# A change to a kernel

A Trainium2 kernel in raw Bass. Each change is traced through the code before it is run; then its result is given, and at the end why.

## The inputs

From the reference program:

~~~python
kernel_name = 'mk_lm_tower_d1_tok_ids768_r4_d7879d'
~~~

The reference program's inputs, by name, type and shape:

~~~text
x: int32 [8, 256]
L0_tok_emb_table: float32 [50257, 64]
L0_tok_spos0: float32 [3, 64]
L0_tok_spos1: float32 [3, 64]
L0_attn_gamma_in: float32 [192]
L0_attn_beta_in: float32 [192]
L0_attn_W_in: float32 [192, 768]
L0_attn_conv_w: float32 [384, 3]
L0_attn_conv_b: float32 [384]
L0_attn_x_proj_w: float32 [2, 384, 44]
L0_attn_dt_w: float32 [2, 12, 384]
L0_attn_dt_b: float32 [2, 384]
L0_attn_A_log: float32 [2, 384, 16]
L0_attn_D_skip: float32 [2, 384]
L0_attn_merge_w: float32 [2]
L0_attn_gamma_out: float32 [384]
L0_attn_beta_out: float32 [384]
L0_attn_W_out: float32 [384, 192]
L0_ffn_router_w: float32 [8, 192]
L0_ffn_probe_w: float32 [24, 192]
L0_ffn_router_emb: float32 [8, 24]
L0_ffn_fatigue: float32 [8]
L0_ffn_energy: float32 [8]
L0_ffn_w_fast1: float32 [8, 192, 768]
L0_ffn_w_slow1: float32 [8, 192, 768]
L0_ffn_h_fast1: float32 [8, 192, 768]
L0_ffn_m_gate1: float32 [8]
L0_ffn_b1: float32 [8, 768]
L0_ffn_w_fast2: float32 [8, 768, 192]
L0_ffn_w_slow2: float32 [8, 768, 192]
L0_ffn_h_fast2: float32 [8, 768, 192]
L0_ffn_m_gate2: float32 [8]
L0_ffn_b2: float32 [8, 192]
~~~

## The kernel

This version passes the check below. Parts that the changes do not touch are left out, as marked.

~~~python
import concourse.bass as bass
from concourse import mybir
from contextlib import ExitStack
FP32 = mybir.dt.float32
BF16 = mybir.dt.bfloat16
I32 = mybir.dt.int32
U32 = mybir.dt.uint32
ALU = mybir.AluOpType
ACT = mybir.ActivationFunctionType
AX = mybir.AxisListType
P = 128
BATCH, SEQ = 8, 256
TOK = BATCH * SEQ
TILES = TOK // P
SUB = 64
NPOS = 3
C = 192
KT, KC = 2, C // 2
DI = 384
DB = DI // P
NS = 16
RANK = 12
GT = 512
NG = TOK // GT
TG = GT // P
SG = GT // SEQ
NQ, QN = 4, 4
E, H = 8, 768
HB = H // P
HT = TILES // 2
SP = 3
DR = 24
RC = E + DR + 1 + E
# ... lines 34 to 37 left out
PER_QUAD = 2 * DB
# ... lines 39 to 42 left out
GATE_W = 2 * TG * DI
class Steps:
    def __init__(self, eng, sem, base=0):
        self.eng, self.sem, self.base, self.n = eng, sem, base, 0
# ... lines 47 to 49 left out
    def wait(self):
        self.eng.wait_ge(self.sem, self.base + self.n)
    def then(self, ins):
        self(ins)
        self.wait()
def build(nc, tok, emb, spos, pos, chan, w_in, gb_in, xproj, dt_w, gb_out, w_out, merge, w_route, emb_t,
          energy, fatigue, gates12, b1, b2, wf1, ws1, hf1, wf2, ws2, hf2, gates_dram, b_rows, x_rows, y_rows, out):
    ctx = ExitStack()
    with ctx:
        def sb(name, shape, dt=FP32):
            return ctx.enter_context(nc.sbuf_tensor(name, shape, dt))
        def sem(name):
            return ctx.enter_context(nc.semaphore(name))
# ... lines 63 to 70 left out
        merge_sb = sb("merge_sb", [P, 2])
        w_route_sb = sb("w_route_sb", [KC, KT, RC])
# ... lines 73 to 76 left out
        b2_sb = sb("b2_sb", [E, C])
# ... lines 78 to 83 left out
        before = sb("before", [P, P])
# ... lines 85 to 93 left out
        resid = sb("resid", [P, TILES, C])
        stats = sb("stats", [P, TILES, 6])
        mv = sb("mv", [P, TILES, 2])
        rs = sb("rs", [P, TILES])
        mv2 = sb("mv2", [P, TILES, 2])
        rs2 = sb("rs2", [P, TILES])
# ... lines 100 to 104 left out
        gain_1 = sb("gain_1", [P, E])
# ... lines 106 to 108 left out
        arena = sb("arena", [P, ARENA])
        used = [0]
        def cut(shape, dt=FP32, parts=P):
            n = 1
            for s in shape:
                n *= s
            words = n if dt != BF16 else n // 2
            assert used[0] + words <= ARENA, used[0]
            v = arena[0:parts, used[0]:used[0] + words]
            used[0] += words
            if dt != FP32:
                v = v.bitcast(dt)
            if len(shape) == 2:
                v = v.rearrange("p (a b) -> p a b", b=shape[1])
            if len(shape) == 3:
                v = v.rearrange("p (a b c) -> p a b c", b=shape[1], c=shape[2])
            if len(shape) == 4:
                v = v.rearrange("p (a b c d) -> p a b c d", b=shape[1], c=shape[2], d=shape[3])
            return v
        u_all = [cut([DB, GT]) for _ in range(NG)]
        y_all = [m.rearrange("p a b -> p (a b)").rearrange("p (t d) -> p t d", d=DI) for m in u_all]
        temps = used[0]
        dt_all = [[cut([DB, GT]) for _ in range(2)] for _ in range(NG)]
        c_all = cut([NG, GT], BF16, parts=96)
# ... lines 133 to 137 left out
        dtu = [ln_flat[:, DB * GT * d:DB * GT * (d + 1)].rearrange("p (b t) -> p b t", b=DB) for d in range(2)]
        used[0] = temps
        conv = [cut([DB, GT]) for _ in range(2)]
        sz = [cut([TG, DI]) for _ in range(2)]
        gate_in = [cut([2, TG, DI]) for _ in range(2)]
        used[0] = fronts
        w_in_sb = cut([KT, 2 * DI], parts=KC)
# ... lines 145 to 152 stand in the diff
        rows = cut([TILES, SUB])
# ... lines 154 to 158 left out
        sel_r = cut([TILES, 2])
# ... lines 160 to 168 stand in the diff
        xn_t = [cut([KT, GT], parts=KC) for _ in range(2)]
        used[0] = 0
        slot_rows = cut([SLOTS, C])
# ... lines 172 to 177 left out
        w1 = cut([E, KT, H], parts=KC + 1)
# ... lines 179 to 184 left out
        routed = cut([TILES, RC])
        w_out_sb = cut([DB, C])
# ... lines 187 to 192 left out
        def y_back(g):
# ... lines 194 to 201 stand in the diff
        assert used[0] <= w2_at + E * HB * C
        x_g_t = [ln_flat[0:KC, KT * GT * i:KT * GT * (i + 1)].rearrange("p (k t) -> p k t", k=KT) for i in range(2)]
        h_pos = [ln_flat[:, H * i:H * i + H] for i in range(2)]
        h_t = [ln_flat[:, H * (2 + i):H * (3 + i)].rearrange("p (a b) -> p a b", b=P) for i in range(2)]
        gate_t = ln_flat[0:E, 0:TOK]
        by_et = [ln_flat[:, TOK + E * TILES * i:TOK + E * TILES * (i + 1)] for i in range(8)]
# ... lines 208 to 213 stand in the diff
        past_n = cut([SLOTS], parts=1)
        slot_expert = cut([SLOTS], I32, parts=1)
        cnt_i, cnt_s = (cut([E], I32) for _ in range(2))
# ... lines 217 to 223 left out
        ps = ctx.enter_context(nc.psum_tensor("ps", [P, 8, 512], FP32))
# ... lines 225 to 245 left out
        s_res = sem("resid_ready")
        s_nega = sem("decay_rate_exp_ready")
        s_xn = sem("xn_ready")
        s_xn_ps = sem("xn_transposed")
# ... lines 250 to 253 left out
        s_conv = sem("conv_ready")
        s_u = sem("u_ready")
        s_split = sem("bc_split_ready")
# ... lines 257 to 260 left out
        s_rc = sem("softplus_pos_corrected")
# ... lines 262 to 271 stand in the diff
        s_skip = sem("skip_diagonals_ready")
        s_w_out = sem("w_out_loaded")
        s_yv = sem("y_left_banks")
        s_added = sem("layer_output_added")
        s_ln2 = sem("expert_norm_variance_ready")
        s_rstd2 = sem("expert_norm_rstd_ready")
        s_rstd_y = sem("y_norm_rstd_ready")
        s_ln_y = sem("y_norm_variance_ready")
        s_x = sem("dtu_ready")
        s_c_ps = sem("c_broadcast_ready")
        s_decay = sem("decay_ready")
        s_in = sem("scan_input_ready")
        s_scan = sem("scan_done")
        s_mul = sem("c_multiplied")
        s_sum = sem("y_summed")
        s_yn = sem("y_normed")
        s_yt_ps = sem("y_transposed")
        s_yt = sem("y_t_ready")
        s_o_ps = sem("out_product")
        s_xg = sem("x_g_ready")
        s_xg_ps = sem("x_g_transposed")
        s_xg_t = sem("x_g_t_ready")
        s_r_ps = sem("router_product")
        s_r = sem("router_sums_kept")
# ... lines 296 to 298 left out
        s_ge = sem("gate_exp_ready")
# ... lines 300 to 306 stand in the diff
        s_w1 = sem("first_weights_ready")
        s_w2 = sem("second_weights_ready")
        s_bias = sem("bias_row_loaded")
        s_xs = [sem("expert_inputs_stored_0"), sem("expert_inputs_stored_1")]
# ... lines 311 to 332 left out
        s_rset = sem("router_setup_product")
# ... lines 334 to 340 stand in the diff
            eng.sem_inc(s_passed, 1)
        block = ctx.enter_context(nc.Block())
        @block.sync
        def _(sp):
            sp.dma_start(tok_sb[:], tok).then_inc(s_tok, 16)
            sp.dma_start(spos_sb.rearrange("p a b c -> p (a b c)"), spos.to_broadcast([P, 2 * NPOS * SUB])).then_inc(s_front, 16)
            sp.dma_start(pos_sb, pos).then_inc(s_front, 16)
            sp.wait_ge(s_setup_v, 1)
            loads = [(chan_sb[:], chan), (w_in_sb, w_in), (gb_in_sb[:], gb_in),
                     (dt_w_sb[0:RANK, :], dt_w[0]), (dt_w_sb[32:32 + RANK, :], dt_w[1]),
# ... lines 351 to 360 stand in the diff
                      (b2_sb[:], b2)]
            assert len(loads) == PAR_LOADS, len(loads)
            for dst, src in loads:
                sp.dma_start(dst, src).then_inc(s_par, 16)
            for g in range(NG):
                sp.wait_ge(s_gate_in, g + 1)
                sp.dma_start(gates_dram[g], gate_in[g % 2].rearrange("p a b c -> p (a b c)")).then_inc(s_gate_st[g % 2], 16)
            for g in range(NG):
# ... lines 369 to 388 stand in the diff
                    sp.dma_start(raw1[k], src[bass.ds(e, 1), :, :, :].rearrange("e p a b -> (e p) a b")).then_inc(s_raw1, 16)
            def load_second(e):
                for k, src in enumerate((wf2, ws2, hf2)):
                    sp.dma_start(raw2[k], src[bass.ds(e, 1), :, :, :].rearrange("e p a b -> (e p) a b")).then_inc(s_raw2, 16)
            sp.dma_start(w1[KC:KC + 1, 0:LATE, 1, :], b1[:, 0:LATE, :]).then_inc(s_bias, 16)
            load_first(0)
            load_second(0)
            with sp.Fori(1, E) as e:
                sp.wait_ge(s_w1, e)
                load_first(e)
                sp.wait_ge(s_w2, e)
                load_second(e)
            sp.wait_ge(s_o2, SLOTS)
            sp.wait_ge(s_scatter, 16 * SLOTS)
            for g in range(NG):
                sp.dma_start(y_back(g), y_rows[TOP * GT * g:TOP * GT * (g + 1), :].rearrange("(t p k) c -> p t (k c)", p=P, k=TOP)).then_inc(s_back[g], 16)
# ... lines 405 to 409 left out
        def _(pool):
# ... lines 411 to 446 left out
            for h in range(2):
                half = slice(HT * h, HT * (h + 1))
                pool.wait_ge(s_lnin, h + 1)
                g_.tensor_tensor(resid[:, half, :], resid[:, half, :], ln_in[:, half, :], ALU.add).then_inc(s_res, 1)
            pool.wait_ge(s_par, 16 * PAR_LOADS)
            for g in range(NG):
# ... lines 453 to 455 left out
                for i in range(2):
                    last = g_.tensor_tensor(gate_in[g % 2][:, i], sz[g % 2], gb_out_sb[:, i:i + 1, :].to_broadcast([P, TG, DI]), ALU.mult)
                last.then_inc(s_gate_in, 1)
# ... lines 459 to 464 stand in the diff
                        d, blk = divmod(k, DB)
                        if blk == 0:
                            pool.wait_ge(s_b_ld[d], 16 * G + 16)
                            pool.wait_ge(s_x, 2 * g + d + 1)
                        pool.wait_ge(s_mul, PER_QUAD * G + k + 1)
                        g_.tensor_tensor(state[blk], dtu[d][:, blk:blk + 1, :].to_broadcast([P, QN, GT]),
                                         b_bc[d], ALU.mult).then_inc(s_in, 1)
# ... lines 472 to 480 left out
            def gather(first, end):
# ... lines 482 to 487 stand in the diff
            for i in range(2):
                pool.wait_ge(s_xs[i], 16 * NG // 2)
            for b, (first, end) in enumerate(zip(BATCHES, BATCHES[1:])):
                gather(first, end)
                pool.wait_ge(s_gather, 16 * end)
                pool.sem_inc(s_slot_in, end - first)
# ... lines 494 to 501 left out
        @block.vector
# ... lines 503 to 509 stand in the diff
            def moments(src, t0, n, m, done):
                for t in range(n):
                    st(v.bn_stats(stats[:, t0 + t, :], src(t)))
                st.wait()
# ... lines 514 to 516 left out
            def newton(t0, n, m, root):
                var, r, a, b = m[:, t0:t0 + n, 1], root[:, t0:t0 + n], nt1[:, t0:t0 + n], nt2[:, t0:t0 + n]
                st.then(v.tensor_tensor(a, r, r, ALU.mult))
                st.then(v.scalar_tensor_tensor(b, var, EPS, a, ALU.add, ALU.mult))
                st.then(v.tensor_scalar(a, b, -0.5, 1.5, ALU.mult, ALU.add))
                st.then(v.tensor_tensor(r, r, a, ALU.mult))
# ... lines 523 to 551 left out
            def norm_twice(h):
                half = slice(HT * h, HT * (h + 1))
                dve.wait_ge(s_rstd, h + 1)
                newton(HT * h, HT, mv, rs)
                st.then(v.tensor_tensor(nt1[:, half], rs[:, half], rs[:, half], ALU.mult))
                v.tensor_tensor(mv2[:, half, 1], mv[:, half, 1], nt1[:, half], ALU.mult).then_inc(s_ln_in, 1)
                for t in range(HT * h, HT * (h + 1)):
                    last = v.tensor_scalar(ln_in[:, t, :], resid[:, t, :], mv[:, t, 0:1], rs[:, t:t + 1], ALU.subtract, ALU.mult)
                last.then_inc(s_lnin, 1)
                dve.wait_ge(s_lnin, h + 1)
                dve.wait_ge(s_rstd_in, h + 1)
                newton(HT * h, HT, mv2, rs2)
# ... lines 564 to 599 left out
            def convolve(g):
                for blk in range(DB):
                    dve.wait_ge(s_xi, DB * g + blk + 1)
                    if g >= 2:
                        dve.wait_ge(s_u, DB * (g - 2) + blk + 1)
                    cv = conv[g % 2][:, blk, :].rearrange("p (s t) -> p s t", t=SEQ)
                    bank = ps[:, 2 + blk, :]
                    xi = bank.rearrange("p (s t) -> p s t", t=SEQ)
                    st.then(v.tensor_scalar(conv[g % 2][:, blk, :], bank, chan_sb[:, blk, 1:2], chan_sb[:, blk, CH_CB:CH_CB + 1],
                                            ALU.mult, ALU.add))
                    st.then(v.scalar_tensor_tensor(cv[:, :, 1:SEQ], xi[:, :, 0:SEQ - 1], chan_sb[:, blk, 0:1],
# ... lines 611 to 618 stand in the diff
            constants()
# ... lines 620 to 633 stand in the diff
                st.then(v.tensor_scalar(w, e, 1.0, None, ALU.add))
                v.scalar_tensor_tensor(w, w, -1.0, e, ALU.add, ALU.subtract).then_inc(s_c, 1)
            def dt_sum(n):
                dt = dt_all[n // 2][n % 2]
# ... lines 638 to 643 stand in the diff
                        dve.wait_ge(s_split, n // 2)
                    split_c(n // 2)
# ... lines 646 to 671 stand in the diff
                dve.wait_ge(s_decay, i + 1)
                dve.wait_ge(s_in, i + 1)
# ... lines 674 to 676 left out
                v.tensor_tensor_scan(x, a, x, 0.0, ALU.mult, ALU.add).then_inc(s_scan, 1)
# ... lines 678 to 706 left out
            def moments_y(g):
# ... lines 708 to 722 stand in the diff
                dve.wait_ge(s_o_ps, g + 1)
                part = resid[:, TG * g:TG * (g + 1), :]
                v.tensor_tensor(part.rearrange("p (a b) c -> p a (b c)", b=2), part.rearrange("p (a b) c -> p a (b c)", b=2),
                                ps[:, 3:5, 0:2 * C], ALU.add).then_inc(s_added, 1)
                dve.wait_ge(s_added, g + 1)
                moments(lambda t: resid[:, TG * g + t, :], TG * g, TG, mv2, s_ln2)
            def norm_x(g):
                dve.wait_ge(s_rstd2, g + 1)
                newton(TG * g, TG, mv2, rs2)
                if g >= 2:
                    dve.wait_ge(s_xg_ps, g - 1)
                    dve.wait_ge(s_xs[g % 2], 16)
                for t in range(TG):
# ... lines 736 to 749 stand in the diff
                norm_x(g)
            for i in range(2):
                dve.wait_ge(s_xs[i], 16 * NG // 2)
            dve.wait_ge(s_r, NG)
            dve.wait_ge(s_nrm, 1)
            st(v.tensor_reduce(rt_1["n2"][:], rt_sq, AX.X, ALU.add))
            st.wait()
            dve.sem_inc(s_nrm_r, 1)
# ... lines 758 to 810 left out
            st.then(v.tensor_tensor(base_row, end_slot, n_slots, ALU.subtract))
            st(v.tensor_scalar(base_row, base_row, float(P), None, ALU.mult))
            st.then(v.tensor_tensor(offs, run_tot, tot, ALU.subtract))
# ... lines 814 to 819 stand in the diff
            for k in range(TOP):
# ... lines 821 to 835 left out
            dve.sem_inc(s_place, 1)
# ... lines 837 to 843 left out
            v.scalar_tensor_tensor(dst_row, held, -1.0, empty_s, ALU.add, ALU.add).then_inc(s_dst, 1)
# ... lines 845 to 854 stand in the diff
                v.tensor_scalar(h_pos[half].rearrange("p (a b) -> p a b", a=2), ps[:, 0:2, 0:HH], 0.0, None, ALU.max).then_inc(s_hr, 1)
            def keep(s):
                dve.wait_ge(s_o2, s + 1)
                row = slot_rows[:, bass.ds(s, 1), :].rearrange("p a c -> p (a c)") if not isinstance(s, int) else slot_rows[:, s, :]
                v.tensor_copy(row, ps[:, 3, 0:C]).then_inc(s_y, 1)
# ... lines 860 to 864 left out
            keep(SLOTS - 1)
# ... lines 866 to 872 stand in the diff
                        last = v.scalar_tensor_tensor(resid[:, i, :], y_back(g)[:, t, C * k:C * k + C], rt_1[f"g{k}"][:, i:i + 1],
                                                      resid[:, i, :], ALU.mult, ALU.add)
                        if k == 0:
                            st(last)
                    if k == 0:
                        st.wait()
                last.then_inc(s_final, 1)
        @block.scalar
        def _(act):
# ... lines 882 to 884 left out
            def rstd(t0, n, m, root, ready, k, done):
                act.wait_ge(ready, k)
                st.then(a.activation(nt2[:, t0:t0 + n], m[:, t0:t0 + n, 1], ACT.Ln, bias=eps_sb[:]))
                a.activation(root[:, t0:t0 + n], nt2[:, t0:t0 + n], ACT.Exp, scale=-0.5).then_inc(done, 1)
# ... lines 889 to 911 left out
            norm_roots(1)
# ... lines 913 to 927 stand in the diff
                    act.wait_ge(s_b_st[g % 2], 32)
                a.activation(lb[g % 2], ps[0:96, 0, :], ACT.Copy).then_inc(s_lb, 1)
            a.preload_act_table_set("natural_log_exp_and_others")
            keep_lb(0)
            for g in range(NG):
                for d in range(2):
                    n = 2 * g + d
                    if n >= SP:
                        act.wait_ge(s_dt, n - SP + 1)
# ... lines 937 to 944 left out
                    for blk in range(DB):
                        act.wait_ge(s_dt_ps, DB * n + blk + 1)
                        bias = chan_sb[:, blk, CH_DTB + d:CH_DTB + d + 1]
                        bank = ps[:, DT_BANK + DB * d + blk, :]
# ... lines 949 to 956 left out
            def exps(k, g, G):
# ... lines 958 to 961 left out
                lo, hi = (1, SEQ) if d == 0 else (0, SEQ - 1)
                for n in range(QN):
                    q = G - NQ * g
                    scale = neg_a[:, blk, d, bass.ds(q * QN + n, 1)]
                    last = a.activation(out_b[:, n, :, lo:hi], src[:, :, lo:hi], ACT.Exp, scale=scale)
                last.then_inc(s_decay, 1)
            def keep_y(g):
                act.wait_ge(s_sum, SUM0 + NQ * PER_QUAD * (g + 1))
                a.activation(y_all[g].rearrange("p t d -> p (t d)"), y_ps, ACT.Copy).then_inc(s_yv, 1)
            act.wait_ge(s_dt, 2 * NG)
            for g in range(NG):
                for k in range(PER_QUAD):
                    exps(k, g, NQ * g)
                    if g and k == DB:
                        keep_y(g - 1)
                with act.Fori(NQ * g + 1, NQ * (g + 1)) as G:
# ... lines 978 to 1015 stand in the diff
            act.wait_ge(s_nrm_r, 2)
            a.activation(rt_1["n"][:], rt_1["n2"][:], ACT.Sqrt).then_inc(s_nrm_r, 1)
            act.wait_ge(s_gd, 1)
            a.activation(rt_1["e"][:], rt_1["d"][:], ACT.Exp).then_inc(s_ge, 1)
            for part in range(4):
                act.wait_ge(s_gt_ps, part + 1)
                a.activation(gate_t[:, GT * part:GT * (part + 1)], ps[0:E, 3 + part, :], ACT.Copy).then_inc(s_gt, 1)
# ... lines 1023 to 1053 left out
        def _(pe):
            t_ = nc.tensor
            mm = t_.matmul
            def transpose(o, src, parts, start=True):
                return mm(o, src, ident[0:parts, 0:parts], start=start, stop=True, is_transpose=True, skip_group_check=True)
# ... lines 1059 to 1067 left out
            for g in range(NG):
# ... lines 1069 to 1078 left out
                for t in range(TG):
# ... lines 1080 to 1082 left out
                    for k in range(KT):
                        last = mm(ps[:, 5 + n % 3, 0:DI], x[:, k, P * t:P * t + P], w_in_sb[:, k, DI:2 * DI], start=k == 0, stop=k == KT - 1)
                    last.then_inc(s_z, 1)
            def projections(g):
# ... lines 1087 to 1100 stand in the diff
            for g in range(NG):
                pe.wait_ge(s_lb, g + 1)
                for d in range(2):
                    for blk in range(DB):
                        if g:
                            pe.wait_ge(s_pos, DB * (2 * (g - 1) + d) + blk + 1)
                        mm(ps[:, DT_BANK + DB * d + blk, :], dt_w_sb[32 * d:32 * d + RANK, P * blk:P * blk + P],
                           lb[g % 2][32 * d:32 * d + RANK, :], start=True, stop=True).then_inc(s_dt_ps, 1)
# ... lines 1109 to 1116 left out
            def add(k, G, opens=False):
                blk = k % DB
                pe.wait_ge(s_mul, PER_QUAD * G + k + 1 + MUL0)
                for n in range(QN):
                    for t in range(TG):
                        c = t * DB + blk
                        first = opens and n == 0 and (t == 0 or c // 4 != (c - DB) // 4)
                        last = transpose(y_ps[:, P * c:P * c + P], prod[k % 2][:, n, P * t:P * t + P], P, start=first)
                last.then_inc(s_sum, 1)
            def skip_term(g, tiles):
                for t in tiles:
                    for blk in range(DB):
                        c = t * DB + blk
                        mm(y_ps[:, P * c:P * c + P], u_all[g][:, blk, P * t:P * t + P], skip[:, blk, :], start=False, stop=True,
                           skip_group_check=True)
            def quad(g, G, first=False, tiles=()):
# ... lines 1133 to 1141 left out
                add(3, G)
# ... lines 1143 to 1149 stand in the diff
            mm(ps[:, 7, 0:E], ones[0:DR, :], emb_sq[:], start=True, stop=True)
            for k in range(KT):
                last = mm(ps[0:KC, 7, (1 + k) * E:(2 + k) * E], w_probe[:, KC * k:KC * k + KC], emb_t_sb[:], start=True, stop=True)
            last.then_inc(s_rset, 1)
            pe.sem_inc(s_sum, SUM0)
            for g in range(NG):
# ... lines 1156 to 1158 left out
                quad(g, NQ * g + NQ - 1, tiles=(2, 3))
            add(PER_QUAD - 1, NG * NQ - 1)
# ... lines 1161 to 1199 stand in the diff
            mm(ps[:, 1, 0:TILES * E], ones[:], hot_cols, start=True, stop=True).then_inc(s_cnt, 1)
            pe.wait_ge(s_gate, 1)
            for part in range(4):
# ... lines 1203 to 1221 stand in the diff
                return t_.value_load(slot_expert[0:1, bass.ds(s, 1)], min_val=0, max_val=E - 1)
# ... lines 1223 to 1245 left out
            def h_transposes(s, half):
# ... lines 1247 to 1250 left out
                    last = transpose(ps[:, 4 + j // 3, P * (j % 3):P * (j % 3) + P], h_pos[half][:, P * j:P * j + P], P)
                last.then_inc(s_ht_ps, 1)
            pe.wait_ge(s_dst, 1)
            pe.wait_ge(s_one, 1)
            pe.wait_ge(s_bias, 32)
            pe.sem_inc(s_ht_ps, 2)
            x_transposes(0, 0)
            first_product(0, 0, expert_of(0))
            x_transposes(1, 1)
# ... lines 1260 to 1280 left out
def kernel(**inputs):
# ... lines 1282 to 1322 left out
    gates_dram = nc.dram_tensor("gates_dram", (NG, P, GATE_W), FP32, kind="Internal").ap()
    b_rows = nc.dram_tensor("b_rows", (2, NG * NS, GT), FP32, kind="Internal").ap()
    x_rows = nc.dram_tensor("x_rows", (TOK, C), FP32, kind="Internal").ap()
    y_rows = nc.dram_tensor("y_rows", (TOP * TOK + SLOTS * P, C), FP32, kind="Internal").ap()
    build(nc, gates_dram=gates_dram, b_rows=b_rows, x_rows=x_rows, y_rows=y_rows, out=out, **aps)
    r = run_bass_kernel_spmd(nc, [arrays], core_ids=[0])
    return r.results[0]["out"].reshape(BATCH, SEQ, C)
~~~

## The check

Each version is built for the chip and then run in the instruction-level simulator with its race detector on. The run must end, and the outputs must be finite and agree with the reference within bounds. A version can fail by a data race, a semaphore race, a deadlock, NaN or inf, wrong values, a read of memory that it has not written, or a refusal by the build. The simulator fills memory that was never written with NaN and refuses most reads of bytes that still belong to an earlier tile.

## Change 1, to the kernel above

~~~diff
--- before.py
+++ after.py
@@ -145,8 +145,7 @@
         pos_sb = cut([2, C])
         spos_sb = cut([2, NPOS, SUB])
         w_probe = cut([C], parts=DR)
-        w_lb = cut([DB, 96])
-        w_c = cut([DB, 96])
+        w_x = cut([DB, P])
         dt_w_sb = cut([DI], parts=64)
         gb_out_sb = cut([2, DI])
         after_params = used[0]
@@ -160,9 +159,8 @@
         mix = [cut([HT, SUB]) for _ in range(2)]
         used[0] = after_params
         lb = [cut([GT], parts=96) for _ in range(2)]
-        c_rest = cut([GT], parts=96)
-        c_hi = cut([GT], BF16, parts=96)
-        c_mid = cut([GT], BF16, parts=96)
+        c_rest = cut([GT])[96:P]
+        c_parts = [[cut([GT], BF16)[96:P] for _ in range(3)] for _ in range(2)]
         sp_pos, sp_e, sp_w = zip(*[[cut([DB, GT]) for _ in range(3)] for _ in range(SP)])
         used[0] -= 3 * DB * GT
         xn = [cut([TG, C]) for _ in range(2)]
@@ -194,8 +192,10 @@
             return w2_flat[:, TG * TOP * C * g:TG * TOP * C * (g + 1)].rearrange("p (t c) -> p t c", t=TG)
         LATE = E // 2
         used[0] = w1_at + LATE * KT * H
-        gate_back = [cut([2, TG, DI]) for _ in range(2)]
+        gate_even, gate_odd = (cut([2, TG, DI]) for _ in range(2))
         assert used[0] <= w2_at
+        used[0] = temps
+        gate_back = [cut([2, TG, DI]), gate_odd, gate_even, gate_odd]
         used[0] = w2_at + LATE * HB * C
         y_t = [cut([DB, GT]) for _ in range(2)]
         x_g = [cut([TG, C]) for _ in range(2)]
@@ -208,6 +208,7 @@
         tot, run_tot, offs, not_first = (m.rearrange("p (e t) -> p e t", e=E) for m in by_et[0:4])
         full, hots, *picked = (m.rearrange("p (t e) -> p t e", e=E) for m in by_et[4:8])
         used[0] = tables
+        B2_BANKS, B2_AT = (3, 4, 5, 6, 7, 0, 1, 2), P
         where_f, slot_f, place_f = (cut([TOP, TILES]) for _ in range(3))
         where_i, slot_i, place_i = (cut([TOP, TILES], I32) for _ in range(3))
         past = cut([SLOTS, E], parts=1)
@@ -262,10 +263,10 @@
         s_l = sem("softplus_log_ready")
         s_lb_ps = sem("dt_and_b_product")
         s_lb = sem("dt_and_b_rows_ready")
-        s_cc_ps = sem("c_product")
+        s_stack = [sem("c_parts_stacked_0"), sem("c_parts_stacked_1")]
         s_gate_in = sem("gate_terms_ready")
         s_gate_st = [sem("gate_terms_stored_0"), sem("gate_terms_stored_1")]
-        s_gate_ld = [sem("gate_terms_loaded_0"), sem("gate_terms_loaded_1")]
+        s_gate_ld = [sem(f"gate_terms_loaded_{i}") for i in range(4)]
         s_b_st = [sem("b_rows_stored_0"), sem("b_rows_stored_1")]
         s_b_ld = [sem("b_forward_loaded"), sem("b_backward_loaded")]
         s_dt = sem("dt_ready")
@@ -300,7 +301,7 @@
         s_gate = sem("gates_ready")
         s_gt_ps = sem("gates_transposed")
         s_gt = sem("gates_t_ready")
-        s_gb = sem("gated_b2_product")
+        s_counted = sem("counts_read")
         s_acc = sem("accumulator_started")
         s_raw1 = sem("raw_first_weights_loaded")
         s_raw2 = sem("raw_second_weights_loaded")
@@ -334,7 +335,7 @@
         s_wr = sem("router_weights_ready")
         s_store = sem("stored")
         s_passed = sem("waits_passed")
-        FRONT_LOADS, PAR_LOADS = 2, 24
+        FRONT_LOADS, PAR_LOADS = 2, 20
         DT_BANK = 2
         MUL0, SUM0 = DB, 2
         def alone(eng):
@@ -351,10 +352,8 @@
                      (merge_sb[:], merge.to_broadcast([P, 2])),
                      (gb_out_sb.rearrange("p a b -> p (a b)"), gb_out.to_broadcast([P, 2 * DI]))]
             for d in range(2):
-                loads.append((w_lb[:, :, 32 * d:32 * d + RANK], xproj[:, d, :, 0:RANK]))
-                loads.append((w_lb[:, :, 64 + NS * d:64 + NS * (d + 1)], xproj[:, d, :, RANK:RANK + NS]))
-                for r in range(3):
-                    loads.append((w_c[:, :, 32 * r + NS * d:32 * r + NS * (d + 1)], xproj[:, d, :, RANK + NS:RANK + 2 * NS]))
+                for at, first, n in ((32 * d, 0, RANK), (64 + NS * d, RANK, NS), (96 + NS * d, RANK + NS, NS)):
+                    loads.append((w_x[:, :, at:at + n], xproj[:, d, :, first:first + n]))
             loads += [(w_route_sb[:, :, 0:E + DR], w_route), (emb_t_sb[:], emb_t[0:DR, 0:E]), (w_probe, emb_t[0:DR, E:E + C]),
                       (energy_sb[:], energy.to_broadcast([P, E])), (fatigue_sb[:], fatigue.to_broadcast([P, E])),
                       (mg_sb[:].rearrange("p a b -> p (a b)"), gates12.to_broadcast([P, 2 * E])),
@@ -369,20 +368,27 @@
                 sp.wait_ge(s_lb, g + 1)
                 for d in range(2):
                     sp.dma_start(b_rows[d, NS * g:NS * (g + 1), :], lb[g % 2][64 + NS * d:64 + NS * (d + 1), :]).then_inc(s_b_st[g % 2], 16)
+                sp.wait_ge(s_split, g + 1)
+                for r in range(3):
+                    sp.dma_start(c_all[32 * r:32 * (r + 1), g, :], c_parts[g % 2][r]).then_inc(s_stack[g % 2], 16)
             for i in range(2):
                 sp.wait_ge(s_b_st[i], 32 * NG // 2)
             def load_b(G, d):
                 sp.dma_start(b_bc[d].rearrange("p n t -> p (n t)"),
                              b_rows[d, bass.ds(QN * G, QN), :].rearrange("(o n) t -> o (n t)", o=1).to_broadcast([P, QN * GT])).then_inc(s_b_ld[d], 16)
             sp.wait_ge(s_dt_ps, NG * 2 * DB)
-            sp.wait_ge(s_dt, 2 * NG)
+            load_b(0, 0)
             sp.wait_ge(s_rset, 1)
-            load_b(0, 0)
             load_b(0, 1)
-            with sp.Fori(1, NG * NQ) as G:
-                for d in range(2):
-                    sp.wait_ge(s_in, PER_QUAD * G + DB * d - DB)
-                    load_b(G, d)
+            def load_quads(first, end):
+                with sp.Fori(first, end) as G:
+                    for d in range(2):
+                        sp.wait_ge(s_in, PER_QUAD * G + DB * d - DB)
+                        load_b(G, d)
+            load_quads(1, 2 * NQ)
+            sp.wait_ge(s_scan, PER_QUAD * (NQ + 1))
+            sp.dma_start(gate_back[0].rearrange("p a b c -> p (a b c)"), gates_dram[0]).then_inc(s_gate_ld[0], 16)
+            load_quads(2 * NQ, NG * NQ)
             sp.wait_ge(s_sum, SUM0 + NG * NQ * PER_QUAD)
             def load_first(e):
                 for k, src in enumerate((wf1, ws1, hf1)):
@@ -459,6 +465,7 @@
             for n in range(2 * NG):
                 pool.wait_ge(s_c, n + 1)
                 g_.tensor_tensor(sp_pos[n % SP], sp_pos[n % SP], sp_w[n % SP], ALU.subtract).then_inc(s_rc, 1)
+            pool.wait_ge(s_dt, 2 * NG)
             for g in range(NG):
                 with pool.Fori(NQ * g, NQ * (g + 1)) as G:
                     for k in range(PER_QUAD):
@@ -482,6 +489,7 @@
                 for s in range(first, end):
                     g_.indirect_dma_start(out=slot_rows[:, s, :], out_offset=None, in_=x_rows,
                                           in_offset=bass.IndirectOffsetOnAxis(ap=src_row[:, s:s + 1].bitcast(U32), axis=0)).then_inc(s_gather, 16)
+            pool.wait_ge(s_yn, 1)
             for e in range(LATE):
                 combine(e)
             pool.wait_ge(s_src, 1)
@@ -503,7 +511,7 @@
         def _(dve):
             v = nc.vector
             st = Steps(dve, v_step)
-            v.memset(w_lb, 0.0)
+            v.memset(w_x, 0.0)
             v.memset(w_route_sb[:, :, E + DR:E + DR + 1], 1.0)
             v.memset(eps_sb[:], EPS)
             v.memset(ones[:], 1.0).then_inc(s_setup_v, 1)
@@ -611,8 +619,8 @@
                                                    cv[:, :, 1:SEQ], ALU.mult, ALU.add))
                     v.scalar_tensor_tensor(cv[:, :, 0:SEQ - 1], xi[:, :, 1:SEQ], chan_sb[:, blk, 2:3],
                                            cv[:, :, 0:SEQ - 1], ALU.mult, ALU.add).then_inc(s_conv, 1)
+            norm_twice(1)
             convolve(0)
-            norm_twice(1)
             norm_in(2)
             convolve(1)
             norm_in(3)
@@ -620,14 +628,15 @@
             convolve(2)
             convolve(3)
             def split_c(g):
-                dve.wait_ge(s_cc_ps, g + 1)
-                bank = ps[0:96, 1, :]
-                st(v.tensor_copy(c_all[0:32, g, :], bank[0:32, :]))
-                st.then(v.tensor_copy(c_hi, bank))
-                st.then(v.tensor_tensor(c_rest, bank, c_hi, ALU.subtract))
-                st(v.tensor_copy(c_all[32:64, g, :], c_rest[32:64, :]))
-                st.then(v.tensor_copy(c_mid[64:96, :], c_rest[64:96, :]))
-                v.tensor_tensor(c_all[64:96, g, :], c_rest[64:96, :], c_mid[64:96, :], ALU.subtract).then_inc(s_split, 1)
+                hi, mid, lo = c_parts[g % 2]
+                bank = ps[96:P, 0, :]
+                dve.wait_ge(s_lb_ps, g + 1)
+                if g >= 2:
+                    dve.wait_ge(s_stack[g % 2], 48)
+                st.then(v.tensor_copy(hi, bank))
+                st.then(v.tensor_tensor(c_rest, bank, hi, ALU.subtract))
+                st.then(v.tensor_copy(mid, c_rest))
+                v.tensor_tensor(lo, c_rest, mid, ALU.subtract).then_inc(s_split, 1)
             def correction(n):
                 w, e = sp_w[n % SP], sp_e[n % SP]
                 dve.wait_ge(s_e, n + 1)
@@ -638,6 +647,8 @@
                 dve.wait_ge(s_l, n + 1)
                 dve.wait_ge(s_rc, n + 1)
                 v.tensor_tensor(dt, sp_pos[n % SP], dt, ALU.add).then_inc(s_dt, 1)
+            def times_u(g, d):
+                v.scalar_tensor_tensor(dtu[d], dt_all[g][d], merge_sb[:, d:d + 1], u_all[g], ALU.mult, ALU.mult).then_inc(s_x, 1)
             for n in range(2 * NG):
                 if n % 2 == 0:
                     if n:
@@ -646,26 +657,23 @@
                 correction(n)
                 if n:
                     dt_sum(n - 1)
+                if n == 4:
+                    dve.wait_ge(s_res, 2)
+                    dve.wait_ge(s_xn_ps, NG)
+                    dve.wait_ge(s_dt, n)
+                    times_u(0, 0)
+                    times_u(0, 1)
+            dve.sem_inc(s_mul, MUL0)
+            dve.sem_inc(s_scan, PER_QUAD)
             dt_sum(2 * NG - 1)
-            def times_u(g, d):
-                v.scalar_tensor_tensor(dtu[d], dt_all[g][d], merge_sb[:, d:d + 1], u_all[g], ALU.mult, ALU.mult).then_inc(s_x, 1)
-            dve.wait_ge(s_rset, 1)
-            st(v.tensor_copy(gain_1[:], ps[:, 7, 0:E]))
-            st.wait()
-            v.tensor_copy(w_route_sb[:, :, E + DR + 1:RC], ps[0:KC, 7, E:(1 + KT) * E].rearrange("p (k e) -> p k e", k=KT)).then_inc(s_wr, 1)
-            dve.wait_ge(s_res, 2)
-            dve.wait_ge(s_xn_ps, NG)
             dve.wait_ge(s_dt, 2 * NG)
-            times_u(0, 0)
-            times_u(0, 1)
             for i in range(2):
                 dve.wait_ge(s_b_st[i], 32 * NG // 2)
+                dve.wait_ge(s_stack[i], 48 * NG // 2)
             for d in range(2):
                 for b in range(2):
                     st(v.memset(decay[d][b].rearrange("p n (s t) -> p n s t", t=SEQ)[:, :, :, 0 if d == 0 else SEQ - 1], 0.0))
             st.wait()
-            dve.sem_inc(s_mul, MUL0)
-            dve.sem_inc(s_scan, PER_QUAD)
             def scan(k, G):
                 d, blk = divmod(k, DB)
                 i = PER_QUAD * G + k
@@ -708,15 +716,15 @@
                 dve.wait_ge(s_yv, g + 1)
                 moments(lambda t: y_all[g][:, t, :], TG * g, TG, mv, s_ln_y)
             def gate_y(g):
-                dve.wait_ge(s_gate_ld[g % 2], 16 * (g // 2 + 1))
+                dve.wait_ge(s_gate_ld[g], 16)
                 for t in range(TG):
                     i = TG * g + t
-                    st(v.scalar_tensor_tensor(y_all[g][:, t, :], y_all[g][:, t, :], mv[:, i, 0:1], gate_back[g % 2][:, 0, t, :],
+                    st(v.scalar_tensor_tensor(y_all[g][:, t, :], y_all[g][:, t, :], mv[:, i, 0:1], gate_back[g][:, 0, t, :],
                                               ALU.subtract, ALU.mult))
                 st.wait()
                 for t in range(TG):
                     i = TG * g + t
-                    last = v.scalar_tensor_tensor(y_all[g][:, t, :], y_all[g][:, t, :], rs[:, i:i + 1], gate_back[g % 2][:, 1, t, :],
+                    last = v.scalar_tensor_tensor(y_all[g][:, t, :], y_all[g][:, t, :], rs[:, i:i + 1], gate_back[g][:, 1, t, :],
                                                   ALU.mult, ALU.add)
                 last.then_inc(s_yn, 1)
             def add_layer(g):
@@ -736,14 +744,21 @@
                     i = TG * g + t
                     last = v.tensor_scalar(x_g[g % 2][:, t, :], resid[:, i, :], mv2[:, i, 0:1], rs2[:, i:i + 1], ALU.subtract, ALU.mult)
                 last.then_inc(s_xg, 1)
-            for h in range(2):
-                moments_y(2 * h)
-                moments_y(2 * h + 1)
-                dve.wait_ge(s_rstd_y, h + 1)
-                newton(HT * h, HT, mv, rs)
-                if h == 0:
-                    gate_y(0)
-            for g in range(NG):
+            moments_y(0)
+            moments_y(1)
+            moments_y(2)
+            dve.wait_ge(s_rset, 1)
+            st(v.tensor_copy(gain_1[:], ps[:, 7, 0:E]))
+            st.wait()
+            v.tensor_copy(w_route_sb[:, :, E + DR + 1:RC], ps[0:KC, 7, E:(1 + KT) * E].rearrange("p (k e) -> p k e", k=KT)).then_inc(s_wr, 1)
+            dve.wait_ge(s_rstd_y, 1)
+            newton(0, HT, mv, rs)
+            gate_y(0)
+            moments_y(3)
+            for g in range(NG):
+                if g + 1 == 2:
+                    dve.wait_ge(s_rstd_y, 2)
+                    newton(HT, HT, mv, rs)
                 if g + 1 < NG:
                     gate_y(g + 1)
                 add_layer(g)
@@ -814,6 +829,7 @@
             st.then(v.tensor_tensor(offs, offs, base_row.unsqueeze(2).to_broadcast([P, E, TILES]), ALU.add))
             st.then(v.tensor_tensor(full, ps[:, 0, 0:TILES * E].rearrange("p (t e) -> p t e", e=E),
                                     offs.rearrange("p e t -> p t e"), ALU.add))
+            dve.sem_inc(s_counted, 1)
             for k in range(TOP):
                 st(v.tensor_tensor(picked[k], full, rt[f"hot{k}"], ALU.mult))
             st.wait()
@@ -845,10 +861,10 @@
             for i in range(2):
                 last = v.memset(slot_x_t[i][KC:KC + 1, KT - 1, :], 1.0)
             last.then_inc(s_one, 1)
-            for part in range(4):
-                dve.wait_ge(s_gb, part + 1)
-                res_g = resid[:, TG * part:TG * part + TG, :]
-                v.tensor_tensor(res_g, res_g, ps[:, 4:4 + TG, 0:C], ALU.add).then_inc(s_acc, 1)
+            for first, bank, n in ((5, 0, 3), (0, 3, 5)):
+                part = resid[:, 2 * first:2 * (first + n), :].rearrange("p (a b) c -> p a (b c)", b=2)
+                last = v.tensor_tensor(part, part, ps[:, bank:bank + n, B2_AT:B2_AT + 2 * C], ALU.add)
+            last.then_inc(s_acc, 1)
             def relu(s, half):
                 dve.wait_ge(s_h_ps, s + 1)
                 dve.wait_ge(s_ht_ps, s + 1)
@@ -866,7 +882,7 @@
             for g in range(NG):
                 dve.wait_ge(s_back[g], 16)
                 if g == 0:
-                    dve.wait_ge(s_acc, 4)
+                    dve.wait_ge(s_acc, 1)
                 for k in range(TOP):
                     for t in range(TG):
                         i = g * TG + t
@@ -913,15 +929,15 @@
             for g in range(NG):
                 if 0 < g < NG - 1:
                     keep_xn_t(g + 1)
-                for blk in range(DB):
-                    act.wait_ge(s_conv, DB * g + blk + 1)
-                    a.activation(u_all[g][:, blk, :], conv[g % 2][:, blk, :], ACT.Silu).then_inc(s_u, 1)
                 if g >= 2:
                     act.wait_ge(s_gate_in, g - 1)
                 for t in range(TG):
                     n = TG * g + t
                     act.wait_ge(s_z, n + 1)
                     a.activation(sz[g % 2][:, t, :], ps[:, 5 + n % 3, 0:DI], ACT.Silu).then_inc(s_sz, 1)
+                for blk in range(DB):
+                    act.wait_ge(s_conv, DB * g + blk + 1)
+                    a.activation(u_all[g][:, blk, :], conv[g % 2][:, blk, :], ACT.Silu).then_inc(s_u, 1)
             def keep_lb(g):
                 act.wait_ge(s_lb_ps, g + 1)
                 if g >= 2:
@@ -978,38 +994,43 @@
                     for k in range(PER_QUAD):
                         exps(k, g, G)
             def load_gate(g):
-                act.dma_start(gate_back[g % 2].rearrange("p a b c -> p (a b c)"), gates_dram[g]).then_inc(s_gate_ld[g % 2], 16)
+                act.dma_start(gate_back[g].rearrange("p a b c -> p (a b c)"), gates_dram[g]).then_inc(s_gate_ld[g], 16)
             act.wait_ge(s_sum, SUM0 + NG * NQ * PER_QUAD)
             act.dma_start(w_out_sb, w_out).then_inc(s_w_out, 16)
-            load_gate(0)
             load_gate(1)
+            load_gate(2)
             keep_y(NG - 1)
             for h in range(2):
                 rstd(HT * h, HT, mv, rs, s_ln_y, NG // 2 * (h + 1), s_rstd_y)
-            for g in range(NG + 1):
-                if g:
-                    rstd(TG * (g - 1), TG, mv2, rs2, s_ln2, g, s_rstd2)
-                if g == NG:
+            def keep_y_t(g):
+                act.wait_ge(s_yt_ps, g + 1)
+                if g >= 2:
+                    act.wait_ge(s_o_ps, g - 1)
+                a.activation(y_t[g % 2], ps[:, 0:DB, :], ACT.Copy).then_inc(s_yt, 1)
+                if g == 1:
+                    act.wait_ge(s_yn, g + 1)
+                    load_gate(g + 2)
+            def route(g):
+                act.wait_ge(s_xg, g + 1)
+                act.dma_start(x_rows[GT * g:GT * (g + 1), :].rearrange("(t p) c -> p t c", p=P), x_g[g % 2]).then_inc(s_xs[g % 2], 16)
+                act.wait_ge(s_xg_ps, g + 1)
+                if g >= 2:
+                    act.wait_ge(s_r_ps, g - 1)
+                a.activation(x_g_t[g % 2], ps[0:KC, 5:5 + KT, :], ACT.Copy).then_inc(s_xg_t, 1)
+                act.wait_ge(s_r_ps, g + 1)
+                a.activation(routed[:, TG * g:TG * (g + 1), :],
+                             ps[:, 7, :].rearrange("p (t c) -> p t c", t=TG)[:, :, 0:RC], ACT.Copy).then_inc(s_r, 1)
+            keep_y_t(0)
+            for g in range(NG):
+                if g + 1 < NG:
+                    keep_y_t(g + 1)
+                rstd(TG * g, TG, mv2, rs2, s_ln2, g + 1, s_rstd2)
+                if g == NG - 1:
                     act.wait_ge(s_wr, 1)
                     a.activation(gain[:], gain_1[:], ACT.Sqrt).then_inc(s_nrm_r, 1)
-                if g < NG:
-                    act.wait_ge(s_yt_ps, g + 1)
-                    if g >= 2:
-                        act.wait_ge(s_o_ps, g - 1)
-                    a.activation(y_t[g % 2], ps[:, 0:DB, :], ACT.Copy).then_inc(s_yt, 1)
-                    if g + 2 < NG:
-                        act.wait_ge(s_yn, g + 1)
-                        load_gate(g + 2)
                 if g:
-                    act.wait_ge(s_xg, g)
-                    act.dma_start(x_rows[GT * (g - 1):GT * g, :].rearrange("(t p) c -> p t c", p=P), x_g[(g - 1) % 2]).then_inc(s_xs[(g - 1) % 2], 16)
-                    act.wait_ge(s_xg_ps, g)
-                    if g >= 3:
-                        act.wait_ge(s_r_ps, g - 2)
-                    a.activation(x_g_t[(g - 1) % 2], ps[0:KC, 5:5 + KT, :], ACT.Copy).then_inc(s_xg_t, 1)
-                    act.wait_ge(s_r_ps, g)
-                    a.activation(routed[:, TG * (g - 1):TG * g, :],
-                                 ps[:, 7, :].rearrange("p (t c) -> p t c", t=TG)[:, :, 0:RC], ACT.Copy).then_inc(s_r, 1)
+                    route(g - 1)
+            route(NG - 1)
             act.dma_start(w1[KC:KC + 1, LATE:E, 1, :], b1[:, LATE:E, :]).then_inc(s_bias, 16)
             act.wait_ge(s_r, NG)
             a.activation(rt_sq, routed[:, :, E:E + DR], ACT.Square).then_inc(s_nrm, 1)
@@ -1087,14 +1108,10 @@
                 pe.wait_ge(s_u, DB * (g + 1))
                 if g:
                     pe.wait_ge(s_lb, g)
-                for blk in range(DB):
-                    last = mm(ps[0:96, 0, :], w_lb[:, blk, :], u_all[g][:, blk, :], start=blk == 0, stop=blk == DB - 1)
-                last.then_inc(s_lb_ps, 1)
-                if g:
                     pe.wait_ge(s_split, g)
                 for blk in range(DB):
-                    last = mm(ps[0:96, 1, :], w_c[:, blk, :], u_all[g][:, blk, :], start=blk == 0, stop=blk == DB - 1)
-                last.then_inc(s_cc_ps, 1)
+                    last = mm(ps[:, 0, :], w_x[:, blk, :], u_all[g][:, blk, :], start=blk == 0, stop=blk == DB - 1)
+                last.then_inc(s_lb_ps, 1)
             projections(0)
             pe.wait_ge(s_conv, NG * DB)
             pe.wait_ge(s_sz, NG * TG)
@@ -1143,7 +1160,8 @@
                 skip_term(g, tiles)
                 add(4, G)
             pe.wait_ge(s_lb, NG)
-            pe.wait_ge(s_split, NG)
+            for i in range(2):
+                pe.wait_ge(s_stack[i], 48 * NG // 2)
             pe.wait_ge(s_pos, 2 * NG * DB)
             pe.wait_ge(s_skip, 1)
             pe.wait_ge(s_esq, 1)
@@ -1161,39 +1179,47 @@
             pe.wait_ge(s_yv, NG)
             pe.wait_ge(s_w_out, 16)
             pe.wait_ge(s_wr, 1)
-            for g in range(NG + 1):
-                if g < NG:
-                    pe.wait_ge(s_yn, g + 1)
-                    if g:
-                        pe.wait_ge(s_yt, g)
-                    for t in range(TG):
-                        for blk in range(DB):
-                            last = transpose(ps[:, blk, P * t:P * t + P], y_all[g][:, t, P * blk:P * blk + P], P)
-                    last.then_inc(s_yt_ps, 1)
-                    pe.wait_ge(s_yt, g + 1)
-                    if g:
-                        pe.wait_ge(s_added, g)
-                    for t in range(TG):
-                        for blk in range(DB):
-                            last = mm(ps[:, 3 + t // 2, C * (t % 2):C * (t % 2) + C], y_t[g % 2][:, blk, P * t:P * t + P], w_out_sb[:, blk, :],
-                                      start=blk == 0, stop=blk == DB - 1)
-                    last.then_inc(s_o_ps, 1)
+            def y_transposes(g):
+                pe.wait_ge(s_yn, g + 1)
                 if g:
-                    pe.wait_ge(s_xg, g)
-                    if g >= 2:
-                        pe.wait_ge(s_xg_t, g - 1)
-                    for t in range(TG):
-                        for k in range(KT):
-                            last = transpose(ps[0:KC, 5 + k, P * t:P * t + P], x_g[(g - 1) % 2][:, t, KC * k:KC * k + KC], P)
-                    last.then_inc(s_xg_ps, 1)
+                    pe.wait_ge(s_yt, g)
+                for t in range(TG):
+                    for blk in range(DB):
+                        last = transpose(ps[:, blk, P * t:P * t + P], y_all[g][:, t, P * blk:P * blk + P], P)
+                last.then_inc(s_yt_ps, 1)
+            def out_product(g):
+                pe.wait_ge(s_yt, g + 1)
+                if g:
+                    pe.wait_ge(s_added, g)
+                for t in range(TG):
+                    for blk in range(DB):
+                        last = mm(ps[:, 3 + t // 2, C * (t % 2):C * (t % 2) + C], y_t[g % 2][:, blk, P * t:P * t + P], w_out_sb[:, blk, :],
+                                  start=blk == 0, stop=blk == DB - 1)
+                last.then_inc(s_o_ps, 1)
+            def route(g):
+                pe.wait_ge(s_xg, g + 1)
+                if g:
                     pe.wait_ge(s_xg_t, g)
-                    if g >= 2:
-                        pe.wait_ge(s_r, g - 1)
-                    for t in range(TG):
-                        for k in range(KT):
-                            last = mm(ps[:, 7, P * t:P * t + RC], x_g_t[(g - 1) % 2][:, k, P * t:P * t + P], w_route_sb[:, k, :],
-                                      start=k == 0, stop=k == KT - 1)
-                    last.then_inc(s_r_ps, 1)
+                for t in range(TG):
+                    for k in range(KT):
+                        last = transpose(ps[0:KC, 5 + k, P * t:P * t + P], x_g[g % 2][:, t, KC * k:KC * k + KC], P)
+                last.then_inc(s_xg_ps, 1)
+                pe.wait_ge(s_xg_t, g + 1)
+                if g:
+                    pe.wait_ge(s_r, g)
+                for t in range(TG):
+                    for k in range(KT):
+                        last = mm(ps[:, 7, P * t:P * t + RC], x_g_t[g % 2][:, k, P * t:P * t + P], w_route_sb[:, k, :],
+                                  start=k == 0, stop=k == KT - 1)
+                last.then_inc(s_r_ps, 1)
+            y_transposes(0)
+            for g in range(NG):
+                out_product(g)
+                if g + 1 < NG:
+                    y_transposes(g + 1)
+                if g:
+                    route(g - 1)
+            route(NG - 1)
             pe.wait_ge(s_hots, 1)
             hot_cols = hots.rearrange("p t e -> p (t e)")
             mm(ps[:, 0, 0:TILES * E], before[:], hot_cols, start=True, stop=True)
@@ -1203,19 +1229,17 @@
                 for t in range(TG):
                     last = transpose(ps[0:E, 3 + part, P * t:P * t + P], rt["gate"][:, TG * part + t, :], P)
                 last.then_inc(s_gt_ps, 1)
+            pe.wait_ge(s_gt, 4)
+            pe.wait_ge(s_counted, 1)
+            for i in range(TILES):
+                bank = B2_BANKS[i // 2]
+                mm(ps[:, bank, B2_AT + C * (i % 2):B2_AT + C * (i % 2 + 1)], gate_t[:, P * i:P * i + P], b2_sb[:], start=True, stop=True,
+                   skip_group_check=True)
             pe.wait_ge(s_place, 2)
             for i in range(TOP * TILES):
                 last = mm(ps[:, 2, 0:2 * SLOTS], hot_b[:, i, :], hot_a[:, i, :, :].rearrange("p h b -> p (h b)"), start=i == 0, stop=i == TOP * TILES - 1)
             last.then_inc(s_held, 1)
-            pe.wait_ge(s_gt, 4)
-            for part in range(4):
-                if part:
-                    pe.wait_ge(s_acc, part)
-                for t in range(TG):
-                    i = TG * part + t
-                    last = mm(ps[:, 4 + t, 0:C], gate_t[:, P * i:P * i + P], b2_sb[:], start=True, stop=True)
-                last.then_inc(s_gb, 1)
-            pe.wait_ge(s_acc, 4)
+            pe.wait_ge(s_acc, 1)
             w1_flat = w1.rearrange("p e a b -> p (e a b)")
             w2_all = w2.rearrange("p e a b -> p (e a b)")
             def expert_of(s):
~~~

### Trace

1. The diff, in order.
 - Arena: `w_x` [DB, P] replaces `w_lb` and `w_c`. `c_rest` and six bf16 `c_parts` sit on partitions 96 to 127.
 - `gate_back[0]` moves to `temps`; 1 and 3 share `gate_odd`, and 2 is `gate_even`. `B2_BANKS` and `B2_AT` are new.
 - Semaphores: `s_stack`, four `s_gate_ld` and `s_counted` come; `s_cc_ps` and `s_gb` go. `PAR_LOADS` is 20.
 - SP: stack DMAs into `c_all`, an earlier `load_b(0, 0)`, and a gate 0 load between the quads.
 - Pool: waits on `s_dt` and on `s_yn`.
 - DVE: `norm_twice(1)` before `convolve(0)`, a new `split_c`, early `times_u`, early `s_mul`/`s_scan` releases, the `gain_1` read moved, the moments reordered, and the b2 add in two instructions.
 - ACT: gate Silu before u Silu, and the tail reordered.
 - PE: one projection, the tail reordered, and b2 products in eight banks.

2. Load count. Each direction had 2 + 3 loads and now has 3, so the total falls by 4, from 24 to 20. The columns of `w_x` are 0-11, 32-43, 64-95 and 96-127; the gaps are zeroed before `s_setup_v`, which SP waits on. Closed.

3. Space. The parameters shrink by 576 - 384 = 192 words and the C temporaries grow from 1024 to 2048, a net of +832 words (3328 bytes) in that branch. `ARENA` is left out, so the total cannot be formed.

4. Does the single product collide in bank 0? ACT reads `ps[0:96, 0, :]` and DVE reads `ps[96:P, 0, :]`. These are quadrants 0-2 against quadrant 3. The Trainium skill's PSUM page reports different quadrants of one bank clean. PE rewrites the bank only after `s_lb >= g` and `s_split >= g`. For g=1 that is lb(0) and split(0); for g=3 it is 3 and 3. DVE reaches split(g) after work that needs only dt products g-1, so no cycle appears.

5. Are the stack DMAs sound? SP waits `s_split, g + 1`, then sends three [32, 512] bf16 blocks to partitions 0, 32 and 64 of `c_all`, which together fill it. split_c(2) waits `s_stack[0] >= 48`. Only group 0 can have posted by then, because group 2's DMAs need split 3. PE waits 96 on each before the quads read `c_all`. The waits count whole sets of DMAs. Closed.

6. ACT order. z(g) needs sz of earlier tiles and xi(g); xi(1) needs conv(0). None of the printed waits for z needs u(g). convolve(g) needs u(g-2), from an earlier ACT trip. u(3) now ends ACT's loop; the later write of `dt_all` over `conv` is on ACT too, behind its `act.wait_ge(s_u, NG * DB)`. PE's bank waits use `s_conv` and `s_sz`, which still cover banks 2-7.

7. Early `times_u`. At n=4 `dt_sum(3)` has just been issued, so `s_dt` reaches 4 and both halves of `dt_all[0]` are ready. `ln_flat` is free after `s_res >= 2`. Closed.

8. Early releases. `s_mul` and `s_scan` rise before DVE waits on `s_b_st` and `s_stack`. Could Pool or ACT write over `lb` or `c_parts` still being read by DMA? From `fronts`, the parameters take 1536+384+384+192+384+384+768 = 4032 words, `lb` reaches 5056, `c_rest` 5568 and `c_parts` 7104. ACT and Pool wait on `s_dt >= 8`, which frees the softplus buffers but not the last stack DMA. Pool's first d=0 writes wait `s_b_ld[0]`, and `load_b(0, 0)` now precedes `s_rset`. If `decay` lies over words 5568-7104 this is a race; if `prod` lies there, DVE's waits precede its first write. Those cuts are left out (133 to 137), so the question stays open.

9. `load_b(0, 0)` without `s_dt`. Placement of `b_bc` is left out. The remaining split, with `s_rset` before `load_b(0, 1)`, fits `w_probe` at words 2304-2496 lying under the second 2048-word buffer. On that layout the first buffer covers only `w_in_sb` and the position tables, all read long before.

10. Decay memset. ACT writes columns `lo:hi`; the memset writes the excluded column. The bytes are disjoint, and scans follow `st.wait()`.

11. Gate 0. `temps` holds `dt_all[0]`, 3072 words, exactly one gate buffer. SP waits `s_scan >= 30`: 6 released plus 24 scans, all of group 0. The group's exps are done by then. Closed for the old contents. What reuses it next? Pool's combine now waits `s_yn >= 1`, after gate_y(0) has read it. SP's `w1[KC:KC + 1, 0:LATE, 1, :]` DMA waits only on `s_sum`. It touches words from `w1_at + 768`, and `temps` ends at 9216; whether they meet depends on `w1_at`, which is left out.

12. Gates 1 to 3. Gates 1 and 2 load into different buffers after the last sum. Gate 3 reuses `gate_odd` after `s_yn >= 2`, when gate_y(1) is done. Each wait of 16 has its own semaphore.

13. `gain_1`. Bank 7 is now read after moments_y(2). PE does not write bank 7 in the routes before `s_wr`. The y accumulator needs three banks and a four-row C broadcast plausibly four, leaving bank 7 spare; the broadcast bank lines are left out. Nothing printed overwrites it.

14. Tail deadlock test. PE runs yT0, o0, yT1, o1, yT2, route0. DVE runs gate0, moments3, gate1, add0, norm0, newton, gate2, add1, norm1. ACT runs yT copies 0 and 1, rstd0, copy 2, rstd1, route0. o1 needs `s_added` 1, given by add0. norm0 needs `s_rstd2` 1, which needs copy 1, which needs yT1 and `s_yn` 2, already given. norm_x(2) needs route 0, complete in ACT's trip g=1. The last trip skips copy 4 and calls route(3) after the loop. The h=1 rstd needs moments3, which needs `s_gate_ld[0]` first, from SP. No cycle.

15. b2 products. Columns 128 to 511 hold two tiles of 192. Pairs 0-4 go to banks 3-7 and pairs 5-7 to banks 0-2. DVE adds `first=5` (tiles 10-15) from banks 0-2 and `first=0` (tiles 0-9) from banks 3-7, which agrees. `s_gt >= 4` frees banks 3-6; `s_counted` frees 0 and 1, and it follows an `st.then`, so the count reads have completed. The held product shares bank 2 at columns from 0; per the skill's PSUM page its start clears bits and not data, so the b2 values stay. DVE reads after the held product, and PE completes in order. The single `s_acc` is on the second add of a FIFO engine.

16. Weighing. Printed waits close the counts, the banks, the tail and the b2 mapping. The riskiest new access is the stack DMA's read of `c_parts` against scan buffers; DVE's `dve.wait_ge(s_stack[i], 48 * NG // 2)` and PE's equal wait close it for their own writes, while ACT depends on an unseen layout. Second is the `b1` row against `gate_back[0]`. No fault follows from printed lines, so the forecast is a pass, with a data race as the main alternative.

Verdict before the run: it passes the check (chance of passing: 60 in 100).

### Result

The version failed with a data race.

~~~text
RaceCondition: Single-core race (core 0)
WRITE(arena) without proper synchronization with prior op READ(arena) that updates b_rows_stored_0 to 48, but this WRITE only waited on b_rows_stored_0 >= 32. The prior op is SDMA packets on HWDGE queue of SP (qSPDynamicHW) engines 0,1,2,3,4,5,6,7,8,9,10,11,12,13,14,15 (#37 on engine 0).
Prior Instruction I-99 :  SP DMACopy wait:S[dt_and_b_rows_ready]>=3 out=[dt.float32@b_rows_set+16384:[[512, 16], [1, 512]]] in=[dt.float32@arena_set+2710464:[[41984, 16], [1, 512]]] queue=qSPDynamicHW mode=Copy oob_is_err=True cce_op=AluOpType.bypass single_packet=False ant_dge_precooked=True  update:S[b_rows_stored_0]+=16
Current Instruction I-2368 : ACT Activation wait:S[scan_done]>=3 out=[dt.float32@arena_set+23553:[[41984, 128], [256, 2], [1, 255]]] in=[dt.float32@arena_set+6145:[[41984, 128], [256, 2], [1, 255]], 0, dt.float32@neg_a_set:[[96, 128], [1, 1]], 0] func=ActivationFunctionType.Exp 
~~~

## Why change 1 failed

Another version passed the same check. Against the failing version:

~~~diff
--- before.py
+++ after.py
@@ -373,6 +373,7 @@
                     sp.dma_start(c_all[32 * r:32 * (r + 1), g, :], c_parts[g % 2][r]).then_inc(s_stack[g % 2], 16)
             for i in range(2):
                 sp.wait_ge(s_b_st[i], 32 * NG // 2)
+                sp.wait_ge(s_stack[i], 48 * NG // 2)
             def load_b(G, d):
                 sp.dma_start(b_bc[d].rearrange("p n t -> p (n t)"),
                              b_rows[d, bass.ds(QN * G, QN), :].rearrange("(o n) t -> o (n t)", o=1).to_broadcast([P, QN * GT])).then_inc(s_b_ld[d], 16)
@@ -396,7 +397,6 @@
             def load_second(e):
                 for k, src in enumerate((wf2, ws2, hf2)):
                     sp.dma_start(raw2[k], src[bass.ds(e, 1), :, :, :].rearrange("e p a b -> (e p) a b")).then_inc(s_raw2, 16)
-            sp.dma_start(w1[KC:KC + 1, 0:LATE, 1, :], b1[:, 0:LATE, :]).then_inc(s_bias, 16)
             load_first(0)
             load_second(0)
             with sp.Fori(1, E) as e:
@@ -985,6 +985,9 @@
                 act.wait_ge(s_sum, SUM0 + NQ * PER_QUAD * (g + 1))
                 a.activation(y_all[g].rearrange("p t d -> p (t d)"), y_ps, ACT.Copy).then_inc(s_yv, 1)
             act.wait_ge(s_dt, 2 * NG)
+            for i in range(2):
+                act.wait_ge(s_b_st[i], 32 * NG // 2)
+                act.wait_ge(s_stack[i], 48 * NG // 2)
             for g in range(NG):
                 for k in range(PER_QUAD):
                     exps(k, g, NQ * g)
@@ -1031,7 +1034,7 @@
                 if g:
                     route(g - 1)
             route(NG - 1)
-            act.dma_start(w1[KC:KC + 1, LATE:E, 1, :], b1[:, LATE:E, :]).then_inc(s_bias, 16)
+            act.dma_start(w1[KC:KC + 1, :, 1, :], b1).then_inc(s_bias, 16)
             act.wait_ge(s_r, NG)
             a.activation(rt_sq, routed[:, :, E:E + DR], ACT.Square).then_inc(s_nrm, 1)
             act.wait_ge(s_nrm_r, 2)
@@ -1276,7 +1279,7 @@
                 last.then_inc(s_ht_ps, 1)
             pe.wait_ge(s_dst, 1)
             pe.wait_ge(s_one, 1)
-            pe.wait_ge(s_bias, 32)
+            pe.wait_ge(s_bias, 16)
             pe.sem_inc(s_ht_ps, 2)
             x_transposes(0, 0)
             first_product(0, 0, expert_of(0))
~~~

The message and the code decide this: DVE let ACT's first exp start before the `lb` stores were known to be finished.

In the earlier kernel `dve.sem_inc(s_scan, PER_QUAD)` followed `dve.wait_ge(s_b_st[i], 32 * NG // 2)`, so an ACT exp past its `scan_done` wait also had all the `lb` stores behind it. The change puts the increment of 6 before those waits. I-2368 waits only for `scan_done` >= 3, which the release alone meets. ACT's `s_dt` wait does not cover the stores, and on `s_b_st[0]` it has only the wait for 32 from `keep_lb(2)`, the value that the message names.

I-99 is group 2's forward store (16384 / 512 = row 32), and it raises that semaphore to 48. Its source is 2710464 - 64 × 41984 = word 23488, partitions 64 to 79, through 23999. ACT writes words 23553 to 24063, all but 23808, on 128 partitions, so 23553 to 23999 overlap except for that word.

In the third repair hunk, ACT's waits for `s_b_st` at 64 and `s_stack` at 96 cure this by ordering. The first hunk's SP wait puts the `c_parts` reads before `load_b(0, 0)`, and so before Pool's first write.

The Trainium skill's DMA page says only the full increment shows that a DMA's data has landed. A chip could therefore store exp values into `b_rows`; how often is not run.

The trace in hindsight. Step 8 asked the right question, whether ACT could "write over `lb` or `c_parts` still being read by DMA", and then tested only words 5568-7104. It dropped `lb`, and it left ACT without a store wait while step 16 forecast a pass.

The cut of `decay` is left out, but the printed order was evidence. The earlier DVE waited on `s_b_st` just before it cleared `decay` and released `s_scan`, although DVE touches `decay` and not `b_rows` there. That points to `decay` lying over `lb`. Moving the release above the wait removed ACT's only inherited order.

Step 10 compared columns of `decay` and never asked what the bytes held before. Step 16 credited PE's wait with protecting "their own writes", but PE writes only PSUM.

Step 11's second suspicion, the `b1` row over `gate_back[0]`, was left open. It is likely real but not run. The passing version sends one whole row from ACT after `route(NG - 1)`, hence `s_bias` 16, so it does not have that hazard.

To carry over. When a semaphore release moves above waits on the same engine, list every engine that the release lets go and check that each still waits, by itself or through another, for the DMAs reading the bytes it will overwrite.
